# A change to a kernel

A Trainium2 kernel in raw Bass. Each change is traced through the code before it is run; then its result is given, and at the end why.

## The inputs

From the reference program:

~~~python
kernel_name = 'mk_macaron_d1_jaxref_r8_0481f6'
_drawn_inputs = setup_inputs
def setup_inputs(seed: int=0):
    np.random.seed(seed)
    _w = jnp.asarray
    def _L0_attn_setup():
        import jax, jax.numpy as jnp
        import numpy as np
        key = jax.random.key(seed)
        ks = jax.random.split(key, 6)
        B_, S, D, N = (8, 512, 128, 16)
        return {'x': jax.random.normal(ks[0], (B_, S, D), dtype=jnp.float32), 'A': jax.random.normal(ks[1], (N, N), dtype=jnp.float32), 'B': jax.random.normal(ks[2], (D, N), dtype=jnp.float32), 'C': jax.random.normal(ks[3], (N, D), dtype=jnp.float32), 'W_out': jax.random.normal(ks[4], (D, D), dtype=jnp.float32) * 0.02, 'b_out': jax.random.normal(ks[5], (D,), dtype=jnp.float32) * 0.02}
    _L0_attn_in = _L0_attn_setup()
    def _L0_ffn_setup():
        import jax, jax.numpy as jnp
        import numpy as np
        D_IN, D_HID = (128, 512)
        def _ternary(key, shape):
            return jax.random.randint(key, shape, -1, 2).astype(jnp.float32)
        def _tlin(x, w, s):
            return jnp.einsum('bsi,oi->bso', x, w) * s
        key = jax.random.key(seed)
        ks = jax.random.split(key, 12)
        inv = lambda fan: 1.0 / np.sqrt(fan).astype(np.float32)
        return {'x': jax.random.normal(ks[0], (4, 256, D_IN), dtype=jnp.float32), 'w1_w': _ternary(ks[1], (D_HID, D_IN)), 'w1_s': jax.random.uniform(ks[2], (D_HID,), dtype=jnp.float32) * inv(D_IN), 'w2_w': _ternary(ks[3], (D_HID, D_IN)), 'w2_s': jax.random.uniform(ks[4], (D_HID,), dtype=jnp.float32) * inv(D_IN), 'h1_w': _ternary(ks[5], (D_HID, D_HID)), 'h1_s': jax.random.uniform(ks[6], (D_HID,), dtype=jnp.float32) * inv(D_HID), 'h2_w': _ternary(ks[7], (D_HID, D_HID)), 'h2_s': jax.random.uniform(ks[8], (D_HID,), dtype=jnp.float32) * inv(D_HID), 'w3_w': _ternary(ks[9], (D_IN, D_HID)), 'w3_s': jax.random.uniform(ks[10], (D_IN,), dtype=jnp.float32) * inv(D_HID)}
    _L0_ffn_in = _L0_ffn_setup()
    _d = {'L0_attn_x': _L0_attn_in['x'], 'L0_attn_A': _L0_attn_in['A'], 'L0_attn_B': _L0_attn_in['B'], 'L0_attn_C': _L0_attn_in['C'], 'L0_attn_W_out': _L0_attn_in['W_out'], 'L0_attn_b_out': _L0_attn_in['b_out'], 'L0_ffn_w1_w': _L0_ffn_in['w1_w'], 'L0_ffn_w1_s': _L0_ffn_in['w1_s'], 'L0_ffn_w2_w': _L0_ffn_in['w2_w'], 'L0_ffn_w2_s': _L0_ffn_in['w2_s'], 'L0_ffn_h1_w': _L0_ffn_in['h1_w'], 'L0_ffn_h1_s': _L0_ffn_in['h1_s'], 'L0_ffn_h2_w': _L0_ffn_in['h2_w'], 'L0_ffn_h2_s': _L0_ffn_in['h2_s'], 'L0_ffn_w3_w': _L0_ffn_in['w3_w'], 'L0_ffn_w3_s': _L0_ffn_in['w3_s']}
    _x0 = _d['L0_attn_x']
    _d['L0_attn_x'] = jax.random.normal(jax.random.fold_in(jax.random.key(seed), 1), (8, 512, 128), dtype=_x0.dtype)
    del _x0
    return _d
def setup_inputs(seed=0):
    import zlib
    import numpy as np
    out = dict(_drawn_inputs(seed))
    spreads = {}
    factors = {}
    for name, (base, spread) in spreads.items():
        noise = np.random.default_rng([zlib.crc32(name.encode()), seed]).standard_normal(out[name].shape)
        drawn = base * np.exp(spread * noise) if base else spread * noise
        out[name] = jnp.asarray(drawn.astype(out[name].dtype))
    for name, factor in factors.items():
        out[name] = (out[name] * factor).astype(out[name].dtype)
    return out
~~~

## The kernel

This version passes the check below. Parts that the changes do not touch are left out, as marked.

~~~python
from contextlib import ExitStack
import concourse.bass as bass
from concourse import mybir
F32 = mybir.dt.float32
F32R = mybir.dt.float32r
I32 = mybir.dt.int32
U16 = mybir.dt.uint16
ALU = mybir.AluOpType
ACT = mybir.ActivationFunctionType
P = 128
SEQS = 8
LENGTH = 512
STATES = 16
HALVES = 2
SEQH = SEQS // HALVES
# ... lines 16 to 18 left out
CHUNKS = 8
CSTEPS = STEPS // CHUNKS
SCOLS = SEQH * BLOCKS
HCOLS = CSTEPS * SCOLS
N = HALVES * HCOLS
FIRST = 3
SKIP = 1
FIRST_PASS = CHUNKS - FIRST - SKIP
HID = 512
KT = HID // P
# ... lines 29 to 34 stand in the diff
    engine.wait_ge(sem, value)
def build(nc, xT, xtok, w1T, w2T, h1T, h2T, w3T, scales, Ablk, Brep, CTrep, WoutT, ident_d, mask_d, outT):
    with ExitStack() as ctx:
        def sb(name, shape, dt=F32):
            return ctx.enter_context(nc.sbuf_tensor(name, shape, dt))
        def bank(name):
            return ctx.enter_context(nc.psum_tensor(name, [P, N], F32))
        def sem(name):
            return ctx.enter_context(nc.semaphore(name))
# ... lines 44 to 67 left out
        x1c = sb("x1c", [P, N])
        outb = sb("outb", [P, N])
        xnt_f = sb("xnt_f", [P, N])
        xnt_m = sb("xnt_m", [P, N])
        xn2 = sb("xn2", [P, N])
        xb_all = sb("xb_all", [P, CHUNKS * HCOLS])
# ... lines 74 to 77 left out
        s12h = sb("s12h", [P, KT])
        s3h = sb("s3h", [P, 1])
        ident = sb("ident", [P, P])
        mask = sb("mask", [P, 6])
        ones = sb("ones", [P, 1])
# ... lines 83 to 88 stand in the diff
        cw_mix = sb("cw_mix", [P, HALVES, P], F32R)
        part_hi = sb("part_hi", [P, 2, P], F32R)
        part_lo = sb("part_lo", [P, 2, P])
        part_own = sb("part_own", [P, 3, P])
        xt_all = x2_all
        st_f = sb("st_f", [P, QT, 6])
        st_m = sb("st_m", [P, QT, 6])
        mv_f = sb("mv_f", [P, QT, 2])
        mv_m = sb("mv_m", [P, QT, 2])
        ve_f = sb("ve_f", [P, QT])
        ve_m = sb("ve_m", [P, QT])
        rs_f = sb("rs_f", [P, QT])
        rs_m = sb("rs_m", [P, QT])
        nmean = sb("nmean", [P, QT])
        nbias = sb("nbias", [P, QT])
        spare = sb("spare", [P, 1])
        spare_act = sb("spare_act", [P, 1])
        mhalf = sb("mhalf", [P, QT])
        epsc = sb("epsc", [P, QT])
        h = sb("h", [P, HCOLS], F32R)
# ... lines 109 to 115 left out
        MI = bank("MI")
        SC = bank("SC")
        B2 = [F[2], F[0], F[1], F[3]]
        B1 = [(F[4], F[2]), (F[0], F[1]), (F[4], F[2]), (F[1], F[3])]
        B1_START = [(F[4], MI), (SC, FR), (F[1], F[3]), (F[4], MI)]
        B1_NEXT = [(F[4], MI), (SC, FR), (F[4], MI), (SC, F[0])]
# ... lines 122 to 124 left out
        B3_LAST = [SC, FR, F[4], F[0]]
# ... lines 126 to 131 left out
        ld_scan = sem("ld_scan")
# ... lines 133 to 154 left out
        rstd = {k: sem(f"rstd_{k}") for k in "fm"}
        normed = {k: sem(f"normed_{k}") for k in "fm"}
        feat = {k: sem(f"feat_{k}") for k in "fm"}
# ... lines 158 to 164 left out
        th_r = sem("th_r")
        u_r = sem("u_r")
# ... lines 167 to 173 left out
        y2_lo_pool = sem("y2_lo_pool")
        l3_mm = sem("l3_mm")
        y3_hi_r = sem("y3_hi_r")
        y3_lo_dve = sem("y3_lo_dve")
        y3_lo_pool = sem("y3_lo_pool")
# ... lines 179 to 184 stand in the diff
        step_mm = sem("step_mm")
        step_t = sem("step_t")
        step_h = sem("step_h")
        ends_r = sem("ends_r")
        h_ne_r = sem("h_ne_r")
# ... lines 190 to 208 left out
        def l1_banks(g, m, late=False):
            if late:
                return B1_LATE[m]
            if isinstance(g, int) and g <= 1:
                return (B1_START if g == 0 else B1_NEXT)[m]
# ... lines 214 to 219 stand in the diff
            return t.rearrange("p (s b) -> p s b", s=SEQH)
        def slot(c):
            return (c - FIRST) % CHUNKS if isinstance(c, int) else c - FIRST
        @block.tensor
        def _(pe):
            def split_mm(out, layer, k, m, hi, lo, first, last, gen, high=True):
                pairs = ([(w_hi, hi), (w_hi, lo)] if high else []) + ([(w_lo, hi), (w_lo, lo)] if gen else [])
                for i, (w, y) in enumerate(pairs):
                    mm = nc.tensor.matmul(out, wtile(w, layer, k, m), y, start=first and i == 0,
                                          stop=last and i == len(pairs) - 1)
                return mm
            def middle_tokens(mid, att):
                pe.wait_ge(l4_out, mid + 1)
                wait(pe, x2_r, att)
                for q in range(QT):
                    mm = nc.tensor.transpose(MI[:, q * P:(q + 1) * P], x1c[:, q * P:(q + 1) * P], ident[:, :])
                mm.then_inc(tok["m"], 1)
            def front_tokens(g):
                pe.wait_ge(x2_r, g + 1 - CHUNKS)
                wait(pe, xn_lo_r, g)
                wait(pe, y1_r, 4 * g - 2)
                wait(pe, y3_hi_r, 4 * g - 6)
                for q in range(QT):
# ... lines 243 to 249 stand in the diff
                    wait(pe, y3_hi_r, 4 * g - 6)
                for q in range(QT):
                    mm = nc.tensor.transpose(bankt[:, q * P:(q + 1) * P], src[:, q * P:(q + 1) * P], ident[:, :])
                mm.then_inc(feat[kind], 1)
            def layer1(g, m, gen, late=False):
                if m == 0:
                    pe.wait_ge(xn_lo_r, g + 1)
                if isinstance(g, int) and g == 0:
                    if m == 3:
                        pe.wait_ge(y1_r, 1)
                elif isinstance(g, int) and g == 1:
# ... lines 261 to 263 left out
                elif late:
                    if m == 0:
                        wait(pe, y3_hi_r, 4 * g)
                    if m == 2:
                        wait(pe, l4_out, g)
# ... lines 269 to 283 left out
            def layer2(g, m, gen, beside=lambda k: None, ks=range(KT)):
                if m == 0 and ks[0] == 0:
                    if isinstance(g, int) and g == 1:
# ... lines 287 to 291 left out
                if m == 2:
                    wait(pe, l4_out, g)
                for k in ks:
# ... lines 295 to 300 left out
                    mm = split_mm(B2[m][:, :], 2, k, m, y1_hi[:, k, :], y1_lo[:, k, :], k == 0, k == KT - 1, gen)
                    if k == KT - 1:
                        mm.then_inc(l2_mm, 1)
                    beside(k)
            def layer3(g, m, gen, beside=lambda k: None):
                if m == 2:
                    pe.wait_ge(u_r, 4 * g + 7)
                for k in range(KT):
# ... lines 309 to 312 left out
                    mm = split_mm(B3[m][:, :], 3, k, m, y2_hi[:, k, :], y2_lo[:, k, :], k == 0, k == KT - 1, gen)
                    if k == KT - 1:
                        mm.then_inc(l3_mm, 1)
                    beside(k)
            def layer4(g, gen):
                if isinstance(g, int) and g == 0:
                    pe.wait_ge(y3_hi_r, 3)
                else:
                    pe.wait_ge(u_r, 4 * g + 8)
                for k in range(KT):
# ... lines 323 to 327 left out
                    mm = split_mm(B4[:, :], 4, k, 0, y3_hi[:, k, :], y3_lo[:, k, :], k == 0, k == KT - 1, gen)
                mm.then_inc(l4_mm, 1)
            def last_layer3(g, ms, ks, gen):
                for m in ms:
                    for k in ks:
                        if m == 0:
                            pe.wait_ge(y2_lo_pool if k % 2 == 0 else y2_lo_dve, 2 * g + k // 2 + 1)
                        mm = split_mm(B3_LAST[m][:, :], 3, k, m, y2_hi[:, k, :], y2_lo[:, k, :], k == 0, k == KT - 1, gen)
                    if ks[-1] == KT - 1:
                        mm.then_inc(l3_mm, 1)
            def last_layer4(g, r, gen):
                def part(half, ks):
                    cut = slice(half * HCOLS, (half + 1) * HCOLS)
                    for k in ks:
                        mm = split_mm(B4_LAST[half][:, cut], 4, k, 0, y3_hi[:, k, cut], y3_lo[:, k, cut], k == 0, k == KT - 1, gen)
                    return mm
# ... lines 344 to 348 left out
                        pe.wait_ge(y3_lo_dve, (KT - 1) * g + k)
                    part(0, [k])
                    part(1, [k])
                pe.wait_ge(y3_lo_half, r + 1)
# ... lines 353 to 366 stand in the diff
                        pe.wait_ge(mixed, 3)
                    pe.wait_ge(sc_set, n + 1 + SKIP)
                wait(pe, step_h, n * CSTEPS + t)
                if t == 0:
                    states = h_first[:, :] if isinstance(c, int) and c == 0 else h[:, span(CSTEPS - 1)]
                else:
                    states = h[:, span(t - 1)]
                nc.tensor.matmul(SC[:, span(t)], a_mix[:, :], states, start=False, stop=True,
                                 skip_group_check=True).then_inc(step_mm, 1)
            def attention(gb, c):
                pe.wait_ge(step_h, (gb + FIRST_PASS + 1) * CSTEPS)
                wait(pe, x2_r, gb)
                for half in range(HALVES):
                    mm = nc.tensor.matmul(MI[:, half * HCOLS:(half + 1) * HCOLS], cw_mix[:, half, :], h[:, :],
                                          start=True, stop=True)
                mm.then_inc(att_mm, 1)
            def early_turn(g, gen, mid, scan):
                def step(t):
# ... lines 385 to 390 stand in the diff
                    layer2(g, 0, gen, ks=[2])
                    layer4(g - 1, gen)
                    layer2(g, 0, gen, ks=[KT - 1])
                else:
                    layer2(g, 0, gen, lambda k: layer4(g - 1, gen) if k == 2 else None)
                step(0)
                layer2(g, 1, gen)
                middle_tokens(mid, 0)
                step(1)
                layer2(g, 2, gen)
                step(2)
                layer2(g, 3, gen, ks=range(2, KT) if isinstance(g, int) and g == 1 else range(KT))
                step(3)
# ... lines 404 to 410 stand in the diff
                layer3(g, 1, gen)
                step(6)
                layer3(g, 2, gen)
                step(7)
# ... lines 415 to 422 stand in the diff
                    nc.tensor.matmul(SC[:, :], y3_lo[:, 0, 0:P], y3_lo[:, 0, :], start=True, stop=True)
            def first_layer1():
                out = l1_banks(0, 0)
                w = [[wtile(part, layer, 0, 0) for part in (w_hi, w_lo)] for layer in (0, 1)]
# ... lines 427 to 434 left out
                for b in range(2):
                    nc.tensor.matmul(out[b][:, :], w[b][0], xn_lo[:, :], start=False, stop=False)
                    mm = nc.tensor.matmul(out[b][:, :], w[b][1], xn_lo[:, :], start=False, stop=True)
                mm.then_inc(l1_mm, 1)
# ... lines 439 to 449 left out
            def first_layer3(y, gen, *pairs):
                for k, m in pairs:
                    w = wtile(w_hi, 3, k, m)
                    low = y is y2_lo
                    mm = nc.tensor.matmul(B3_FIRST[m][:, :], w, y[:, k, :], start=k == 0 and not low,
                                          stop=k == KT - 1 and low and not gen)
                    if gen:
                        mm = nc.tensor.matmul(B3_FIRST[m][:, :], wtile(w_lo, 3, k, m), y[:, k, :], start=False,
                                              stop=k == KT - 1 and low)
                return mm
            def first_turn(gen):
# ... lines 461 to 500 left out
                to_features("f", xnt_f, FR, 2)
            def middle_turn(g, gen, c):
                mid = g - 1
# ... lines 504 to 518 left out
                middle_tokens(mid, c)
                layer2(g, 2, gen, lambda k: first_pass(3 + k // 2) if k % 2 else None)
                if c > 0:
                    to_features("f", xnt_f, FR, g + 1)
# ... lines 523 to 526 left out
                to_features("m", xnt_m, MI, mid)
                if c == 0:
                    pe.wait_ge(ends_r, 1)
                layer3(g, 0, gen, lambda k: x_times_b(mid) if k == 1 else step(0) if k == KT - 1 else None)
# ... lines 531 to 537 left out
            def last_turn(g, r, gen):
# ... lines 539 to 543 left out
                if isinstance(r, int):
# ... lines 545 to 548 left out
            def turn(k, g, gen, att, scan, joined=True):
                def step(t):
                    if scan is not None:
                        scan_step(scan[0], scan[1], t)
                def opening(i):
                    if att is not None and i == 1:
# ... lines 555 to 565 left out
                to_features("f", xnt_f, FR, g + 1)
# ... lines 567 to 580 left out
            def round_(r, gen):
                gb = r * CHUNKS
                n = gb + FIRST_PASS
                if isinstance(r, int):
                    middle_turn(CHUNKS, gen, 2)
                else:
# ... lines 587 to 593 left out
                    to_features("f", xnt_f, FR, gb + CHUNKS)
# ... lines 595 to 599 left out
                with pe.Fori(2, CHUNKS - 2) as k:
                    turn(k, gb + k + CHUNKS, gen, (gb + k + 1, k + 1), (n + k + 2, k + 2))
                turn(CHUNKS - 2, gb + 2 * CHUNKS - 2, gen, (gb + CHUNKS - 1, CHUNKS - 1), None)
                if isinstance(r, int):
                    pe.wait_ge(h_nes_r, 1)
                    nc.tensor.matmul(MI[0:1, 0:1], h_nes[:, :], ones[:, :], start=True, stop=True).then_inc(agree_mm, 1)
                last_turn(gb + 2 * CHUNKS - 1, r, gen)
            def first_round(gen):
# ... lines 608 to 610 left out
                early_turn(3, gen, 2, (0, FIRST + SKIP))
                with pe.Fori(4, FIRST_PASS + SKIP + 1) as k:
                    early_turn(k, gen, k - 1, (k - 2 - SKIP, k - 2 + FIRST))
# ... lines 614 to 616 left out
            def more_rounds(gen):
                with pe.Fori(1, ROUNDS) as r:
# ... lines 619 to 623 left out
            for q in range(QT):
                if q < QT - 1:
                    pe.wait_ge(normed_first, q + 1)
                else:
                    pe.wait_ge(normed["f"], 1)
                bankt = FR if q < QT // 2 else F[1]
                mm = nc.tensor.transpose(bankt[:, q * P:(q + 1) * P], xnt_f[:, q * P:(q + 1) * P], ident[:, :])
                if q == QT // 2 - 1:
                    mm.then_inc(feat_first, 1)
            mm.then_inc(feat["f"], 1)
# ... lines 634 to 641 left out
            pe.wait_ge(u_r, 2)
            nc.tensor.matmul(SC[:, 0:P], ct[:, :], wout[:, :], start=True, stop=True).then_inc(cw_mm, 1)
            pe.wait_ge(y1_r, 2)
            to_features("f", xnt_f, FR, 1)
# ... lines 646 to 650 left out
            nc.tensor.matmul(SC[0:1, 0:1], ne_sum[:, :], ones[:, :], start=True, stop=True).then_inc(gen_mm, 1)
# ... lines 652 to 666 left out
        def _(dve):
            def statistics(kind, g, tile, st, mv):
                for q in range(QT):
                    i = nc.vector.bn_stats(st[:, q, :], tile[:, q * P:(q + 1) * P])
                i.then_inc(bns[kind], 1)
                dve.wait_ge(bns[kind], g + 1)
                nc.vector.memset(spare[:, :], 0.0)
                for q in range(QT):
                    i = nc.vector.bn_aggr(mv[:, q, :], st[:, q, :])
                i.then_inc(var[kind], 1)
            def first_stats(g):
                if isinstance(g, int) and g == 1:
# ... lines 679 to 685 left out
            def mean_negated(g):
                dve.wait_ge(var["f"], g + 1)
                wait(dve, nbias_r, turned(g))
                nc.vector.tensor_scalar(nmean[:, :], mv_f[:, :, 0], -1.0, None, ALU.mult).then_inc(nmean_r, 1)
            def middle_stats(mid):
                dve.wait_ge(tok["m"], mid + 1)
# ... lines 692 to 702 stand in the diff
            def gate(g, m, late=False):
                dve.wait_ge(th_r, 4 * g + m + 1)
                wait(dve, y1_r, 4 * g + m - 1)
                nc.vector.scalar_tensor_tensor(out=u[:, m % 2, :], in0=th[:, m % 2, :], scalar=1.0,
                                               in1=l1_banks(g, m, late)[0][:, :],
                                               op0=ALU.add, op1=ALU.mult).then_inc(u_r, 1)
            def gated(g, m, late=False):
                dve.wait_ge(u_r, 4 * g + m + 1)
# ... lines 711 to 714 left out
                nc.vector.scalar_tensor_tensor(out=y1[:, m, :], in0=l1_banks(g, m, late)[1][:, :],
                                               scalar=s12h[:, m:m + 1], in1=u[:, m % 2, :],
                                               op0=ALU.mult, op1=ALU.mult).then_inc(y1_r, 1)
# ... lines 718 to 724 left out
            def low1(g):
                dve.wait_ge(y1_hi_r[KT - 1], g + 1)
                nc.vector.tensor_tensor(y1_lo[:, KT - 1, :], y1[:, KT - 1, :], y1_hi[:, KT - 1, :].bitcast(F32),
                                        ALU.subtract).then_inc(y1_lo_last, 1)
            def low(g, k, hi_r, y, y_hi, y_lo, out_sem):
                dve.wait_ge(hi_r, 4 * g + k + 1)
                nc.vector.tensor_tensor(y_lo[:, k, :], y[:, k, :], y_hi[:, k, :].bitcast(F32), ALU.subtract).then_inc(out_sem, 1)
            def layer4(phase, g, c):
                dve.wait_ge(l4_mm, g + 1)
                if phase == 0:
# ... lines 735 to 740 stand in the diff
                    dve.wait_ge(x2_saved, 16 * (gb + 1))
                    wait(dve, out_sem, 16 * gb)
                    res, dst = cols(x2_all, c), outb[:, :]
                nc.vector.scalar_tensor_tensor(out=dst, in0=B4[:, :], scalar=s3h[:, :], in1=res,
                                               op0=ALU.mult, op1=ALU.add).then_inc(l4_out, 1)
            def scan_low(n, t):
                dve.wait_ge(step_t, n * CSTEPS + t + 1)
                nc.vector.tensor_tensor(h[0:64, span(t)], SC[0:64, span(CSTEPS + t)], h[0:64, span(t)].bitcast(F32),
                                        ALU.subtract).then_inc(step_h, 1)
            def attention(gb, c):
# ... lines 751 to 753 left out
                dve.wait_ge(x1_saved, 16 * min(slot(c) + 1, CHUNKS) if isinstance(c, int) else 16 * CHUNKS)
                nc.vector.scalar_tensor_tensor(out=lnin[:, :], in0=MI[:, :], scalar=sc[:, 4 * KT + 1:4 * KT + 2],
# ... lines 756 to 760 left out
            def mix_parts(i):
                if i == 0:
                    dve.wait_ge(parts, 1)
                    dve.wait_ge(cw_ready, 2)
# ... lines 765 to 770 stand in the diff
                                            ALU.mult).then_inc(parts, 1)
            def mix(i):
                dve.wait_ge(parts, 6)
                out = (a_mix[:, :], cw_mix[:, 0, :], cw_mix[:, 1, :])[i]
                nc.vector.scalar_tensor_tensor(out=out, in0=part_lo[:, min(i, 1), :], scalar=mask[:, 2 * i + 1:2 * i + 2],
                                               in1=part_own[:, i, :], op0=ALU.mult, op1=ALU.add).then_inc(mixed, 1)
# ... lines 777 to 789 left out
                gated(g + 1, KT - 1)
                y1_high(g + 1, KT - 1)
                low(g, 3, y3_hi_r, y23, y3_hi, y3_lo, y3_lo_dve)
            def early_turn(g, mid, scan):
                def step(t):
                    if scan is not None and t is not None:
                        scan_low(scan, t)
                    if scan is None and t in (0, 1):
                        mix_parts(t)
                    if scan is None and t == 6:
                        mix(0)
                    if scan is None and t == 7:
                        mix(1)
                        mix(2)
                low1(g)
                xn_low(g + 1)
                layer4(0, g - 1, g - 1)
                step(0)
                first_stats(g + 2)
                mean_negated(g + 2)
                middle_stats(mid)
# ... lines 811 to 817 stand in the diff
                if isinstance(g, int) and g == 1:
                    first_gates(g + 1, lambda t: last_low2() if t == 4 else None, (4, None, None, None))
                else:
                    last_low2()
                    first_gates(g + 1, step, (4, None, 5, None))
                step(6)
                low(g, 1, y3_hi_r, y23, y3_hi, y3_lo, y3_lo_dve)
                step(7)
# ... lines 826 to 831 stand in the diff
                    if c == 0:
                        scan_low(FIRST_PASS - 1, t)
                def step(t):
                    if t is not None:
                        scan_low(FIRST_PASS + c, t)
                if c == 0:
# ... lines 838 to 843 left out
                    middle_stats(mid)
# ... lines 845 to 849 left out
                    normalise("m", mid, MI, mv_m, rs_m, xnt_m)
                    first_pass(7)
                    restart(0)
                else:
# ... lines 854 to 857 left out
                    normalise("f", g + 1, FR, mv_f, rs_f, xnt_f)
                    middle_stats(mid)
                    low(g, 1, y2_hi_r, y23, y2_hi, y2_lo, y2_lo_dve)
                    xn_low(g + 1)
                    normalise("m", mid, MI, mv_m, rs_m, xnt_m)
# ... lines 863 to 873 left out
            def turn(k, g, att, scan, joined=True):
                def step(t):
                    if scan is not None and t is not None:
                        scan_low(scan, t)
                if att is not None:
# ... lines 879 to 885 left out
                normalise("f", g + 1, FR, mv_f, rs_f, xnt_f)
# ... lines 887 to 903 left out
            def last_results(g, r):
                low(g, 1, y3_hi_r, y23, y3_hi, y3_lo, y3_lo_dve)
                low(g, 2, y3_hi_r, y23, y3_hi, y3_lo, y3_lo_dve)
                last_low(slice(0, HCOLS), y3_hi_half, r + 1, y3_lo_half)
                last_low(slice(HCOLS, N), y3_hi_r, 4 * g + 4, y3_lo_dve)
# ... lines 909 to 913 left out
                last_layer4(1, l4_out)
            def last_low(part, ready, value, out_sem):
                dve.wait_ge(ready, value)
                nc.vector.tensor_tensor(y3_lo[:, KT - 1, part], y23[:, KT - 1, part], y3_hi[:, KT - 1, part].bitcast(F32),
                                        ALU.subtract).then_inc(out_sem, 1)
            def last_layer4(half, out_sem):
                cut = slice(half * HCOLS, (half + 1) * HCOLS)
                nc.vector.scalar_tensor_tensor(out=outb[:, cut], in0=B4_LAST[half][:, cut], scalar=s3h[:, :],
                                               in1=cols(x2_all, CHUNKS - 1)[:, cut], op0=ALU.mult, op1=ALU.add).then_inc(out_sem, 1)
# ... lines 923 to 933 left out
            for q in range(QT):
# ... lines 935 to 940 left out
            for q in range(QT):
# ... lines 942 to 944 left out
            nc.vector.tensor_scalar(s1h[:, :], sc[:, 0:KT], 0.5, None, ALU.mult).then_inc(set_up, 1)
            nc.vector.tensor_scalar(s3h[:, :], sc[:, 4 * KT:4 * KT + 1], 0.5, None, ALU.mult).then_inc(set_up, 1)
            dve.wait_ge(set_up, 3)
            nc.vector.tensor_tensor(s12h[:, :], s1h[:, :], sc[:, KT:2 * KT], ALU.mult).then_inc(set_up, 1)
            dve.wait_ge(set_up, 4)
            count(0)
            dve.wait_ge(rstd["f"], 1)
            for q in range(QT):
                nc.vector.tensor_scalar(xnt_f[:, q * P:(q + 1) * P], cols(xt_all, 0)[:, q * P:(q + 1) * P], mv_f[:, q, 0:1],
                                        rs_f[:, q:q + 1], ALU.subtract, ALU.mult).then_inc(normed_first if q < QT - 1 else normed["f"], 1)
            count(1)
            dve.wait_ge(xn_hi_r, 1)
            nc.vector.tensor_tensor(xn_lo[:, 0:N // 2], FR[:, 0:N // 2], xn_hi[:, 0:N // 2].bitcast(F32), ALU.subtract)
            nc.vector.tensor_tensor(xn_lo[:, N // 2:N], F[1][:, N // 2:N], xn_hi[:, N // 2:N].bitcast(F32),
                                    ALU.subtract).then_inc(xn_lo_r, 1)
# ... lines 960 to 975 left out
            nc.vector.tensor_scalar(general[:, :], SC[0:1, 0:1], 0.0, None, ALU.is_gt).then_inc(gen_ready, 1)
            first_stats(2)
            normalise("f", 2, cols(xt_all, 2), mv_f, rs_f, xnt_f)
# ... lines 979 to 989 left out
            nc.vector.tensor_tensor(y1_lo[:, 2, :], y1[:, 2, :], y1_hi[:, 2, :].bitcast(F32), ALU.subtract).then_inc(y1_lo_r, 1)
# ... lines 991 to 997 left out
            with dve.Fori(4, FIRST_PASS + SKIP + 1) as k:
# ... lines 999 to 1001 left out
            def round_(r):
                gb = r * CHUNKS
                if isinstance(r, int):
                    middle_turn(CHUNKS, 2)
                else:
# ... lines 1007 to 1012 left out
                    normalise("f", gb + CHUNKS, FR, mv_f, rs_f, xnt_f)
# ... lines 1014 to 1021 left out
                with dve.Fori(2, CHUNKS - 2) as k:
                    turn(k, gb + k + CHUNKS, (gb + k + 1, k + 1), gb + FIRST_PASS + k + 2)
                if isinstance(r, int):
# ... lines 1025 to 1032 left out
                if isinstance(r, int):
                    dve.wait_ge(agree_mm, 1)
                    nc.vector.tensor_scalar(again[:, :], MI[0:1, 0:1], 0.0, None, ALU.is_gt).then_inc(again_r, 1)
# ... lines 1036 to 1040 left out
            with dve.If_ne(need, 0):
                last_results(2 * CHUNKS - 1, 0)
                with dve.Fori(1, ROUNDS) as r:
# ... lines 1044 to 1048 left out
        def _(act):
            def front(g):
                act.wait_ge(feat["f"], g + 1)
                wait(act, l1_mm, 4 * g)
                nc.scalar.copy(xn_hi[:, :], FR[:, :]).then_inc(xn_hi_r, 1)
            def layer1(g, m, late=False):
                act.wait_ge(l1_mm, 4 * g + m + 1)
                wait(act, u_r, 4 * g + m - 1)
# ... lines 1057 to 1068 left out
            def gelu(g, m, mm, bankt, s, y_hi, y_read, next_mm, hi_r, between):
                act.wait_ge(mm, 4 * g + m + 1)
# ... lines 1071 to 1074 left out
                nc.scalar.activation(y_hi[:, m, :], bankt[:, :], ACT.Gelu, scale=s).then_inc(hi_r, 1)
            def gelu2(g, m, between=lambda: None):
                gelu(g, m, l2_mm, B2[m], sc[:, 2 * KT + m:2 * KT + m + 1], y2_hi,
                     (y3_lo_pool, g) if m == 0 else (y3_lo_dve, (KT - 1) * (g - 1) + m), (l3_mm, 4 * g), y2_hi_r, between)
            def gelu3(g, m, between=lambda: None, banks=B3):
# ... lines 1080 to 1093 stand in the diff
                act.wait_ge(step_h, n * CSTEPS)
                nc.scalar.copy(SC[:, 0:HCOLS], cols(xb_all, c, HCOLS)).then_inc(sc_set, 1)
            def normalise(g, between=lambda: None):
                act.wait_ge(nbias_r, turned(g) + 1)
                wait(act, feat["f"], g)
                for q in range(QT):
                    if q == QT // 2:
                        between()
                    i = nc.scalar.activation(xnt_f[:, q * P:(q + 1) * P], cols(xt_all, g)[:, q * P:(q + 1) * P],
                                             ACT.Identity, bias=nbias[:, q:q + 1], scale=rs_f[:, q:q + 1])
                i.then_inc(normed["f"], 1)
            def early_turn(g, mid, scan):
                def step(t):
                    if scan is not None:
                        scan_step(scan, t)
# ... lines 1109 to 1111 left out
                if isinstance(g, int) and g == 1:
                    gelu2(g, 2)
                    gelu2(g, 3)
                else:
                    normalise(g + 2, lambda: step(2))
                    gelu2(g, 2)
                    step(3)
                    gelu2(g, 3)
                layer1(g + 1, 0)
                layer1(g + 1, 1)
# ... lines 1122 to 1128 stand in the diff
                step(6)
                gelu3(g, 1)
                y1_high(g + 1, 2)
                step(7)
                gelu3(g, 2)
# ... lines 1134 to 1140 stand in the diff
            def middle_turn(g, c):
                mid = g - 1
                def first_pass(t):
                    if c == 0:
                        scan_step(FIRST_PASS - 1, t)
# ... lines 1146 to 1158 left out
                middle_copy(mid)
                keep_xb(mid)
# ... lines 1161 to 1172 left out
            def turn(g, scan):
                def step(t):
                    if scan is not None:
                        scan_step(scan[0], t)
                if scan is not None:
                    inject(scan[0], scan[1])
# ... lines 1179 to 1199 left out
            def last_turn(g, r):
                for m in range(KT):
                    gelu2(g, m)
                if isinstance(r, int):
# ... lines 1204 to 1211 left out
                for part, ready in ((slice(0, HCOLS), y3_hi_half), (slice(HCOLS, N), y3_hi_r)):
# ... lines 1213 to 1227 left out
            act.dma_start(a_raw[:, :], Ablk).then_inc(ld_scan, 16)
            act.dma_start(b_rep[:, :], Brep).then_inc(ld_scan, 16)
            act.dma_start(mask[:, :], mask_d).then_inc(ld_scan, 16)
# ... lines 1231 to 1236 left out
            act.wait_ge(feat["f"], 1)
# ... lines 1238 to 1248 left out
            normalise(1, beside_normalisation)
# ... lines 1250 to 1252 left out
            nc.scalar.copy(cw_rep[:, :], SC[:, 0:P]).then_inc(cw_ready, 1)
            nc.scalar.copy(part_hi[:, 1, :], SC[:, 0:P]).then_inc(cw_ready, 1)
# ... lines 1255 to 1276 left out
            act.wait_ge(ld_scan, 48)
# ... lines 1278 to 1281 left out
            with act.Fori(4, FIRST_PASS + SKIP + 1) as k:
# ... lines 1283 to 1285 left out
            def round_(r):
                gb = r * CHUNKS
                n = gb + FIRST_PASS
                if isinstance(r, int):
# ... lines 1290 to 1301 left out
                with act.Fori(1, CHUNKS - 2) as k:
# ... lines 1303 to 1307 left out
            with act.If_ne(need, 0):
                with act.Fori(1, ROUNDS) as r:
                    round_(r)
        @block.gpsimd
        def _(pool):
            def inverse_std(kind, g, mv, ve, rs):
# ... lines 1314 to 1320 stand in the diff
                wait(pool, l2_mm, 4 * g)
                pool.tensor_tensor(y1_lo[:, m, :], y1[:, m, :], y1_hi[:, m, :].bitcast(F32),
                                   ALU.subtract).then_inc(y1_lo_r if m < KT - 1 else y1_lo_last, 1)
            def low(g, k, hi_r, per, y, y_hi, y_lo, out_sem, free):
                pool.wait_ge(hi_r, 4 * g + k + 1)
                wait(pool, *free)
                pool.tensor_tensor(y_lo[:, k, :], y[:, k, :], y_hi[:, k, :].bitcast(F32), ALU.subtract).then_inc(out_sem, 1)
# ... lines 1328 to 1330 left out
            def bias(g):
                pool.wait_ge(rstd["f"], g + 1)
                pool.wait_ge(nmean_r, turned(g) + 1)
                wait(pool, normed["f"], g)
                pool.tensor_tensor(nbias[:, :], nmean[:, :], rs_f[:, :], ALU.mult).then_inc(nbias_r, 1)
            def early_turn(g, mid):
                inverse_std("f", g + 2, mv_f, ve_f, rs_f)
                bias(g + 2)
                inverse_std("m", mid, mv_m, ve_m, rs_m)
                rest(g, True)
            def middle_turn(g, c):
                if c > 0:
                    inverse_std("f", g + 1, mv_f, ve_f, rs_f)
                inverse_std("m", g - 1, mv_m, ve_m, rs_m)
                rest(g, True)
            def turn(k, g):
                last = isinstance(k, int) and k == CHUNKS - 1
# ... lines 1348 to 1350 left out
            def rest(g, nxt):
                low(g, 0, y2_hi_r, 2, y23, y2_hi, y2_lo, y2_lo_pool, (l3_mm, 4 * g))
                low(g, 2, y2_hi_r, 2, y23, y2_hi, y2_lo, y2_lo_pool, (l3_mm, 4 * g))
                if nxt:
                    layer1(g + 1, range(1))
# ... lines 1356 to 1361 stand in the diff
            pool.wait_ge(ld_w[0], 16)
            pool.wait_ge(ld_w[1], 16)
            pool.wait_ge(w_hi_ready, 2)
            for half in range(2):
                part = [w[:, 0:WOFF[2]].rearrange("p (l n) -> p l n", l=2)[:, :, half * HID // 2:(half + 1) * HID // 2]
                        for w in (w_lo, w_raw, w_hi)]
                pool.tensor_tensor(part[0], part[1], part[2].bitcast(F32), ALU.subtract).then_inc(w_lo1_ready, 1)
# ... lines 1369 to 1373 left out
            with pool.If(is_general != 0):
                pool.wait_ge(w_hi_ready, len(PIECES) - 1)
                pool.wait_ge(w3_hi_ready, 1)
                pool.tensor_tensor(w_lo[:, WOFF[2]:], w_raw[:, WOFF[2]:], w_hi[:, WOFF[2]:].bitcast(F32),
                                   ALU.subtract).then_inc(w_lo_ready, 1)
# ... lines 1379 to 1386 left out
            with pool.Fori(3, FIRST_PASS + SKIP + 1) as k:
# ... lines 1388 to 1390 left out
            def round_(r):
                gb = r * CHUNKS
                if isinstance(r, int):
# ... lines 1394 to 1399 left out
                with pool.Fori(2, CHUNKS - 2) as k:
# ... lines 1401 to 1406 left out
            with pool.If(need != 0):
                with pool.Fori(1, ROUNDS) as r:
                    round_(r)
        @block.sync
        def _(sp):
            for i in range(2):
                sp.dma_start(xt_all[:, i * N // 2:(i + 1) * N // 2], xtok[:, i * N // 2:(i + 1) * N // 2]).then_inc(ld_x0[i], 16)
            for i, (w, lo, hi) in enumerate(((w1T, 0, HID), (w2T, 0, HID), (h1T, 0, HALF), (h1T, HALF, 2 * HALF),
                                             (h2T, 0, HALF), (h2T, HALF, 2 * HALF), (w3T, 0, KT * P))):
                if i == 2:
                    sp.dma_start(cols(xt_all, 1), xtok[:, N:2 * N]).then_inc(ld_x1, 16)
                off, width = PIECES[i]
                sp.dma_start(w_raw[:, off:off + width], w[:, lo:hi]).then_inc(ld_w[i], 16)
            sp.dma_start(xt_all[:, 2 * N:], xtok[:, 2 * N:]).then_inc(ld_x, 16)
            sp.dma_start(x_all[:, :], xT).then_inc(ld_xall, 16)
# ... lines 1422 to 1429 stand in the diff
                    sp.wait_ge(x2_r, gb + c + 1)
                    sp.dma_start(cols(x2_all, c), lnin[:, :]).then_inc(x2_saved, 16)
                    if isinstance(r, int):
                        save_x1(CHUNKS - 2 + c)
                with sp.Fori(0, CHUNKS - 2) as k:
                    sp.wait_ge(x2_r, gb + k + 3)
                    sp.dma_start(cols(x2_all, k + 2), lnin[:, :]).then_inc(x2_saved, 16)
                    sp.wait_ge(l4_out, gb + k + CHUNKS + 1)
                    sp.dma_start(outT[:, bass.ds(k * N, N)], outb[:, :]).then_inc(out_sem, 16)
                k = CHUNKS - 2
                sp.wait_ge(l4_out, gb + k + CHUNKS + 1)
                sp.dma_start(outT[:, k * N:(k + 1) * N], outb[:, :]).then_inc(out_sem, 16)
                k = CHUNKS - 1
                if isinstance(r, int):
                    sp.wait_ge(again_r, 1)
                    sp.reg_load(need, again[0:1, 0:1])
                sp.wait_ge(l4_out_half, r + 1)
                sp.dma_start(outT[:, k * N:k * N + HCOLS], outb[:, 0:HCOLS]).then_inc(out_half, 16)
                sp.wait_ge(l4_out, gb + k + CHUNKS + 1)
                sp.dma_start(outT[:, k * N + HCOLS:(k + 1) * N], outb[:, HCOLS:N]).then_inc(out_sem, 16)
            need = sp.alloc_register("need_sp")
            round_(0)
            with sp.If_ne(need, 0):
                with sp.Fori(1, ROUNDS) as r:
                    round_(r)
                sp.wait_ge(out_sem, 16 * CHUNKS * ROUNDS)
                sp.wait_ge(out_half, 16 * ROUNDS)
            with sp.If_eq(need, 0):
                sp.wait_ge(out_sem, 16 * CHUNKS)
                sp.wait_ge(out_half, 16)
def kernel(**inputs):
# ... lines 1461 to 1467 left out
    x = np.roll(v["attn_x"].reshape(HALVES, SEQH, BLOCKS, CHUNKS, CSTEPS, P), -FIRST, axis=3).transpose(3, 0, 4, 1, 2, 5)
    ablk = np.zeros((2, HALVES, 2, STATES, 2, HALVES, 2, STATES), np.float32)
    for half in range(HALVES):
        ablk[:, half, :, :, :, half, :, :] = v["attn_A"].T[:, None, None, :]
    own = np.kron(np.eye(2), np.ones((STATES, 1)))
    half_own = [np.kron(np.ones((2, 1)), np.kron(np.eye(HALVES)[:, half:half + 1], own)) for half in range(HALVES)]
    arrays = {
        "xT": np.ascontiguousarray(x.transpose(5, 0, 1, 2, 3, 4)).reshape(P, -1),
        "xtok": np.ascontiguousarray(x.reshape(CHUNKS, QT, P, P).transpose(2, 0, 1, 3)).reshape(P, -1),
# ... lines 1477 to 1485 left out
        "mask": np.concatenate([np.tile(own, (2 * HALVES, 1))] + half_own, axis=1).astype(np.float32),
    }
    nc = _bacc.Bacc("TRN2", target_bir_lowering=False, num_devices=1)
    args = [nc.dram_tensor(f"in_{n}", a.shape, _mybir.dt.from_np(a.dtype), kind="ExternalInput").ap()
            for n, a in arrays.items()]
    out = nc.dram_tensor("out", (P, CHUNKS * N), F32, kind="ExternalOutput").ap()
    build(nc, *args, out)
    r = _run(nc, [{f"in_{n}": a for n, a in arrays.items()}], core_ids=[0])
    o = np.asarray(r.results[0]["out"]).reshape(P, CHUNKS, HALVES, CSTEPS, SEQH, BLOCKS)
    return np.ascontiguousarray(o.transpose(2, 4, 5, 1, 3, 0)).reshape(SEQS, LENGTH, P)
~~~

## The check

Each version is built for the chip and then run in the instruction-level simulator with its race detector on. The run must end, and the outputs must be finite and agree with the reference within bounds. A version can fail by a data race, a semaphore race, a deadlock, NaN or inf, wrong values, a read of memory that it has not written, or a refusal by the build. The simulator fills memory that was never written with NaN and refuses most reads of bytes that still belong to an earlier tile.

## Change 1, to the kernel above

~~~diff
--- before.py
+++ after.py
@@ -29,6 +29,7 @@
 QT = N // P
 EPS = 1e-5
 WARM = 19
+SCALED = CHUNKS - FIRST
 def wait(engine, sem, value):
     if isinstance(value, int) and value <= 0:
         return
@@ -83,6 +84,10 @@
         a_raw = sb("a_raw", [P, P])
         a_mix = sb("a_mix", [P, P], F32R)
         b_rep = sb("b_rep", [P, 2 * STATES])
+        b_cent = sb("b_cent", [P, 2 * STATES])
+        averages = sb("averages", [P, P])
+        rs_row = nc.dram_tensor("rs_row", (QT, P), F32)
+        rs_rep = sb("rs_rep", [P, HCOLS])
         ct = sb("ct", [P, P])
         wout = sb("wout", [P, P])
         cw_rep = sb("cw_rep", [P, P])
@@ -179,6 +184,12 @@
         l4_mm = sem("l4_mm")
         l4_out = sem("l4_out")
         x1_saved = sem("x1_saved")
+        av_set = sem("av_set")
+        b_mean_mm = sem("b_mean_mm")
+        b_cent_r = sem("b_cent_r")
+        rs_saved = sem("rs_saved")
+        rs_spread = sem("rs_spread")
+        xb_scaled = sem("xb_scaled")
         xn2_r = sem("xn2_r")
         xb_mm = sem("xb_mm")
         sc_set = sem("sc_set")
@@ -214,6 +225,8 @@
             return B1[m]
         def turned(g):
             return 0 if isinstance(g, int) and g <= 1 else g - 2
+        def through_t(kind, g):
+            return g if kind == "f" else g - SCALED
         def span(t):
             return slice(t * SCOLS, (t + 1) * SCOLS)
         def by_seq(t):
@@ -243,7 +256,7 @@
                     mm = nc.tensor.transpose(FR[:, q * P:(q + 1) * P], lnin[:, q * P:(q + 1) * P], ident[:, :])
                 mm.then_inc(tok["f"], 1)
             def to_features(kind, src, bankt, g):
-                pe.wait_ge(normed[kind], g + 1)
+                pe.wait_ge(normed[kind], through_t(kind, g) + 1)
                 if kind == "f" and not (isinstance(g, int) and g <= 1):
                     wait(pe, xn_lo_r, g)
                     wait(pe, y1_r, 4 * g - 2)
@@ -353,14 +366,22 @@
                 part(0, [KT - 1]).then_inc(l4_mm_half, 1)
                 pe.wait_ge(y3_lo_dve, (KT - 1) * (g + 1))
                 part(1, [KT - 1]).then_inc(l4_mm, 1)
-            def x_times_b(c):
-                pe.wait_ge(xn2_r, c + 1)
+            def x_times_b(c, scaled=False):
+                if scaled:
+                    pe.wait_ge(l4_out, c + 1)
+                else:
+                    pe.wait_ge(xn2_r, c - SCALED + 1)
                 wait(pe, step_h, (c - SKIP) * CSTEPS)
+                b, src = (b_cent, x1c) if scaled else (b_rep, xn2)
                 for j in range(2 * HALVES):
                     half = j % HALVES
-                    mm = nc.tensor.matmul(SC[j * 2 * STATES:(j + 1) * 2 * STATES, 0:HCOLS], b_rep[:, :],
-                                          xn2[:, half * HCOLS:(half + 1) * HCOLS], start=True, stop=True)
+                    mm = nc.tensor.matmul(SC[j * 2 * STATES:(j + 1) * 2 * STATES, 0:HCOLS], b[:, :],
+                                          src[:, half * HCOLS:(half + 1) * HCOLS], start=True, stop=True)
                 mm.then_inc(xb_mm, 1)
+            def b_mean():
+                pe.wait_ge(ld_scan, 48)
+                pe.wait_ge(av_set, 1)
+                nc.tensor.matmul(SC[:, 0:2 * STATES], averages[:, :], b_rep[:, :], start=True, stop=True).then_inc(b_mean_mm, 1)
             def scan_step(n, c, t):
                 if t == 0:
                     if isinstance(n, int) and n == 0:
@@ -385,6 +406,7 @@
                     if scan is not None:
                         scan_step(scan[0], scan[1], t)
                 if isinstance(g, int) and g == 1:
+                    b_mean()
                     layer2(g, 0, gen, ks=range(2))
                     pe.wait_ge(y3_hi_r, KT)
                     layer2(g, 3, gen, ks=range(2))
@@ -404,7 +426,6 @@
                 layer1(g + 1, 0, gen)
                 layer1(g + 1, 1, gen)
                 step(4)
-                to_features("m", xnt_m, MI, mid)
                 layer3(g, 0, gen)
                 step(5)
                 layer1(g + 1, 2, gen)
@@ -415,8 +436,8 @@
                 layer1(g + 1, 3, gen)
                 layer3(g, 3, gen)
                 if isinstance(mid, int) and mid == 0:
-                    pe.wait_ge(ld_scan, 48)
-                x_times_b(mid)
+                    pe.wait_ge(b_cent_r, 1)
+                x_times_b(mid, True)
                 to_features("f", xnt_f, FR, g + 2)
             def zeros(n):
                 for _ in range(n):
@@ -692,11 +713,15 @@
                 statistics("m", mid, MI, st_m, mv_m)
             def normalise(kind, g, bankt, mv, rs, out):
                 dve.wait_ge(rstd[kind], g + 1)
-                wait(dve, feat[kind], g)
+                wait(dve, feat[kind], through_t(kind, g))
                 for q in range(QT):
                     i = nc.vector.tensor_scalar(out[:, q * P:(q + 1) * P], bankt[:, q * P:(q + 1) * P],
                                                 mv[:, q, 0:1], rs[:, q:q + 1], ALU.subtract, ALU.mult)
                 i.then_inc(normed[kind], 1)
+            def scale_xb(c):
+                dve.wait_ge(xb_mm, c + 1)
+                dve.wait_ge(rs_spread, 64 * (c + 1))
+                nc.vector.tensor_tensor(SC[:, 0:HCOLS], SC[:, 0:HCOLS], rs_rep[:, :], ALU.mult).then_inc(xb_scaled, 1)
             def xn_low(g):
                 dve.wait_ge(xn_hi_r, g + 1)
                 nc.vector.tensor_tensor(xn_lo[:, :], FR[:, :], xn_hi[:, :].bitcast(F32), ALU.subtract).then_inc(xn_lo_r, 1)
@@ -735,6 +760,7 @@
                     dve.wait_ge(ld_xall, 16)
                     wait(dve, x1_saved, 16 * g)
                     wait(dve, tok["m"], g)
+                    wait(dve, xb_mm, min(g, SCALED) if isinstance(g, int) else g)
                     res, dst = cols(x_all, c), x1c[:, :]
                 else:
                     gb = g - CHUNKS
@@ -765,6 +791,8 @@
                     for i, raw in enumerate((a_raw, cw_rep)):
                         nc.vector.tensor_tensor(part_lo[:, i, :], raw[:, :], part_hi[:, i, :].bitcast(F32), ALU.subtract).then_inc(parts, 1)
                     return
+                dve.wait_ge(b_mean_mm, 1)
+                nc.vector.tensor_tensor(b_cent[:, :], b_rep[:, :], SC[:, 0:2 * STATES], ALU.subtract).then_inc(b_cent_r, 1)
                 dve.wait_ge(ld_scan, 48)
                 for i in range(3):
                     nc.vector.tensor_scalar(part_own[:, i, :], part_hi[:, min(i, 1), :].bitcast(F32), mask[:, 2 * i:2 * i + 1], None,
@@ -811,7 +839,6 @@
                 step(1)
                 low(g, 1, y2_hi_r, y23, y2_hi, y2_lo, y2_lo_dve)
                 step(2)
-                normalise("m", mid, MI, mv_m, rs_m, xnt_m)
                 step(3)
                 def last_low2():
                     low(g, 3, y2_hi_r, y23, y2_hi, y2_lo, y2_lo_dve)
@@ -826,6 +853,7 @@
                 low(g, 2, y3_hi_r, y23, y3_hi, y3_lo, y3_lo_dve)
                 gate(g + 1, KT - 1)
                 end_turn(g)
+                scale_xb(mid)
             def middle_turn(g, c):
                 mid = g - 1
                 def first_pass(t):
@@ -1080,14 +1108,17 @@
                 gelu(g, m, l3_mm, banks[m], sc[:, 3 * KT + m:3 * KT + m + 1], y3_hi,
                      (y2_lo_pool if m % 2 == 0 else y2_lo_dve, 2 * g + m // 2 + 1), (l4_mm, g), y3_hi_r, between)
             def middle_copy(c):
-                act.wait_ge(feat["m"], c + 1)
+                act.wait_ge(feat["m"], c - SCALED + 1)
                 nc.scalar.copy(xn2[:, :], MI[:, :]).then_inc(xn2_r, 1)
             def scan_step(n, t):
                 act.wait_ge(step_mm, n * CSTEPS + t + 1)
                 nc.scalar.activation(h[:, span(t)], SC[:, span(t)], ACT.Tanh)
                 nc.scalar.activation(SC[0:64, span(CSTEPS + t)], SC[0:64, span(t)], ACT.Tanh).then_inc(step_t, 1)
-            def keep_xb(c):
-                act.wait_ge(xb_mm, c + 1)
+            def keep_xb(c, scaled=False):
+                if scaled:
+                    act.wait_ge(xb_scaled, c + 1)
+                else:
+                    act.wait_ge(xb_mm, c + 1)
                 place = (c + FIRST) % CHUNKS if isinstance(c, int) else c + FIRST
                 nc.scalar.copy(cols(xb_all, place, HCOLS), SC[:, 0:HCOLS]).then_inc(sc_set, 1)
             def inject(n, c):
@@ -1122,7 +1153,6 @@
                 if isinstance(g, int) and g == 1:
                     normalise(g + 2)
                 step(4)
-                middle_copy(mid)
                 step(5)
                 gelu3(g, 0, lambda: layer1(g + 1, 2))
                 y1_high(g + 1, 1)
@@ -1134,7 +1164,7 @@
                 layer1(g + 1, 3)
                 gelu3(g, 3)
                 front(g + 2)
-                keep_xb(mid)
+                keep_xb(mid, True)
             def first_and_gate(g, step):
                 step(1)
                 layer1(g + 1, 2)
@@ -1314,7 +1344,10 @@
                 pool.wait_ge(var[kind], g + 1)
                 pool.tensor_tensor(ve[:, :], mv[:, :, 1], epsc[:, :], ALU.add).then_inc(veps[kind], 1)
                 pool.wait_ge(veps[kind], g + 1)
-                wait(pool, normed[kind], g)
+                if kind == "f" or isinstance(g, int) and g > SCALED:
+                    wait(pool, normed[kind], through_t(kind, g))
+                if kind == "m":
+                    wait(pool, rs_saved, 16 * (min(g, SCALED) if isinstance(g, int) else g))
                 pool.tensor_tensor(rs[:, :], ve[:, :], mhalf[:, :], ALU.pow).then_inc(rstd[kind], 1)
             def low1(g, m):
                 pool.wait_ge(y1_hi_r[m], g + 1)
@@ -1356,6 +1389,7 @@
                 low(g, 0, y3_hi_r, 2, y23, y3_hi, y3_lo, y3_lo_pool, (l4_mm, g))
                 if nxt:
                     layer1(g + 1, range(1, KT - 1))
+            pool.memset(averages[:, :], 1.0 / P).then_inc(av_set, 1)
             pool.wait_ge(set_up, 1)
             inverse_std("f", 0, mv_f, ve_f, rs_f)
             pool.wait_ge(normed["f"], 1)
@@ -1422,8 +1456,18 @@
             def save_x1(k):
                 sp.wait_ge(l4_out, k + 1)
                 sp.dma_start(cols(x_all, k), x1c[:, :]).then_inc(x1_saved, 16)
-            with sp.Fori(0, CHUNKS - 2) as k:
+            with sp.Fori(0, SCALED) as k:
                 save_x1(k)
+                sp.wait_ge(rstd["m"], k + 1)
+                with nc.allow_non_contiguous_dma(reason="a column of four values a partition"):
+                    sp.dma_start(rs_row.rearrange("q p -> p q"), rs_m[:, :]).then_inc(rs_saved, 16)
+                sp.wait_ge(rs_saved, 16 * (k + 1))
+                wait(sp, xb_scaled, k)
+                for j in range(2 * HALVES):
+                    half = rs_row[(j % HALVES) * (QT // HALVES):(j % HALVES + 1) * (QT // HALVES), :]
+                    sp.dma_start(rs_rep[j * 2 * STATES:(j + 1) * 2 * STATES, :],
+                                 half.rearrange("q p -> (q p)").partition_broadcast(2 * STATES)).then_inc(rs_spread, 16)
+            save_x1(SCALED)
             def round_(r):
                 gb = r * CHUNKS
                 for c in range(2):
~~~

### Trace

1. The hunks in order.
 - New constant `SCALED = CHUNKS - FIRST` = 5.
 - New SBUF `b_cent` [128,32], `averages` [128,128], `rs_rep` [128,HCOLS], and DRAM `rs_row` (QT,P).
 - Six new semaphores, and `through_t`, which shifts the "m" counts by 5.
 - `to_features` uses the shifted count.
 - `x_times_b` gets a scaled form: `b_cent` times `x1c`, waiting on `l4_out`.
 - `b_mean` writes `SC[:, 0:32]` and runs first in PE's early turn 1.
 - The early turn loses `to_features("m")`, and its `x_times_b` is now scaled.
 - DVE `normalise` waits on the shifted count; new `scale_xb` multiplies SC in place by `rs_rep`.
 - DVE `layer4` phase 0 waits on `xb_mm`; `mix_parts(1)` computes `b_cent` from SC.
 - The early turn loses `normalise("m")` and gains `scale_xb(mid)`.
 - ACT `middle_copy` and `keep_xb` change their waits, and the early `middle_copy` goes.
 - Pool waits on `rs_saved`, and memsets `averages`.
 - SP stores `rs_m` to DRAM and spreads it over `rs_rep`, five trips, then `save_x1(SCALED)`.

2. Algebra. The normalised product is rs·(x − mean)·B, which equals rs·(x·(B − column mean of B)). `averages` holds 1/128 everywhere, so `b_mean` puts each column's mean of `b_rep` on all 128 partitions. `b_rep` is loaded (`ld_scan` 48) and `averages` is written (`av_set` 1) before it. The formula is sound.

3. Does the spread put each factor in its place? `rs_m[p,q]` goes to `rs_row[q,p]`. Slice j takes half j % 2, so QT/2 rows, flattened q-major, onto partitions 32j to 32j+31. `x_times_b` writes partitions 32j from half j % 2. These agree, and QT·P = N makes half a tile HCOLS columns.

4. Semaphores of the SP loop. At k=0: `x1_saved` 16, `rstd["m"]` 1, `rs_saved` 16, then four DMAs bring `rs_spread` to 64. DVE waits for 64·(0+1), the full total. At k=1 the four DMAs first wait `xb_scaled` ≥ 1, so `rs_rep` has been read; that trip's store to `rs_row` follows `save_x1(1)`, whose `l4_out` 2 is raised by DVE after `scale_xb(0)`. At k=4, `rs_spread` reaches 320. Only full totals are waited for, as the Trainium skill's DMA page demands. No cycle appears there: from the SP loop `scale_xb(k)` needs only the factors of mid k, and those need `middle_stats(k)` earlier in the same turn.

5. Counts at the boundary. Early turns run g=1..5, mid 0..4, five scaled ones. The middle turns have mid 5, 6, 7. At mid 5, `through_t` gives 0, so `to_features` waits `normed` 1, `middle_copy` waits `feat` 1 and `x_times_b` waits `xn2_r` 1. Pool's rs_m overwrite at mid 5 waits `rs_saved` 80. `save_x1` still covers 0..5, then 6 and 7. These close.

6. MI without the removed waits. `middle_tokens(mid+1)` waits `l4_out` mid+2, which DVE raises in its next turn, after `statistics` has itself waited on `bns`. The earlier MI reads are finished. `x1c` is guarded by the added `xb_mm` wait, `x1_saved` and `tok["m"]`.

7. What lives in SC when `b_mean` runs? `B1_NEXT = [..., (SC, F[0])]` and `l1_banks(1, 3)` selects it. Layer 1 of chunk 1, m=3, therefore leaves its first product in SC. `gate(1, 3)` reads it as `l1_banks(g, m, late)[0]`, raising `u_r` to 8.

8. Does PE know that this read is done? `b_mean()` is the first call of early turn 1, and waits only `ld_scan` 48 and `av_set` 1. Both come from a load and a Pool memset that say nothing of `gate(1, 3)`. The call just before, `to_features("f", xnt_f, FR, 2)`, waits `normed["f"]` 3, `xn_lo_r` 2, `y1_r` 6 and `y3_hi_r` 2. `y1_r` 6 means `gated(1, 1)`; it does not reach `u_r` 8. The next waits that would show it, such as those for the last y1 slice of `layer2(1, ...)`, stand after `b_mean`. `layer4(0)` stands after `b_mean`, and its first wait is `y3_hi_r` 3, not `u_r`, so turn 1 was not previously relying on `u_r` 8 at its start.

9. Could an earlier PE wait in `first_turn` cover it? Lines 461 to 500 are left out, so that cannot be excluded. On the printed lines nothing orders the PE write to `SC[:, 0:32]` after DVE's read of SC. The write also has `start=True` in a bank whose 128 partitions DVE reads; the PSUM page of the Trainium skill says a TensorE write and a VectorE read of one bank and quadrant at once raise a collision, with wrong data.

10. A second place: `mix_parts(1)`. DVE's `step` calls it whenever `scan is None` and t is 1. PE's scans start at g=3 with n=0, so turn 2 has no scan to follow; a non-None value there would call `scan_low`. The DVE calls for g=1 and g=2 are left out, but if both carry None, `mix_parts(1)` runs again in turn 2. Its wait `b_mean_mm` 1 already holds, and `SC[:, 0:32]` then holds chunk 0's scaled product instead of the mean. `b_cent` would become wrong for mid 1 onward. That read would also meet ACT's `keep_xb(0)`, which copies the same bank after `front(3)`; DVE has seen only `xn_hi_r` by then, which ACT raises before `keep_xb`.

11. Legality. `scale_xb` has one PSUM input and fp32 PSUM output; the Pool memset is SBUF; DMAs touch SBUF and DRAM. `b_cent` has one PSUM input. `x_times_b(0)` waits `b_cent_r` 1 before reading it. These close.

12. Weighing. The counts, the spread and the chunk boundary hold. SC's use in turn 1 does not: the bank still serves `gate(1, 3)` while `b_mean` has no wait on it, and turn 2 offers a second unordered meeting in the same bank. A repeated `mix_parts(1)` would also give wrong values, but an unordered bank access is met earlier. A data race in SC is the forecast, with wrong values next; the uncertainty is in the unprinted part of `first_turn`.

Verdict before the run: it fails with a data race (chance of passing: 24 in 100).

### Result

The version failed with a data race.

~~~text
PsumBankConflict: PSUM bank conflict (core 0): Activation READ(SC) and the earlier PE WRITE(SC) both use PSUM bank 7, partitions 0-31, and nothing orders them: the earlier instruction is PE instruction #146 and engine Activation is only synchronized with PE instructions through #141.
Prior Instruction I-263 :  PE Matmult wait:S[av_set]>=1 out=[dt.float32@SC_set:[[512, 128], [1, 32]]] in=[dt.float32@b_rep_set:[[32, 128], [1, 32]], dt.float32@averages_set:[[128, 128], [1, 128]]] start_tensor_calc=True stop_tensor_calc=True tile_size=(128, 128) tile_position=(0, 0)  update:S[b_mean_mm]++1
Current Instruction I-10126 : ACT Activation wait:S[u_r]>=6 out=[dt.float32@th_set+512:[[1024, 128], [1, 512]]] in=[dt.float32@SC_set:[[512, 128], [1, 512]], 0, dt.float32@s1h_set+3:[[4, 128], [1, 1]], 0] func=ActivationFunctionType.Tanh  update:S[th_r]++1
~~~

## Trying a fix

Steps 7 and 8: I-263 is `b_mean`; I-10126 is ACT's tanh of `l1_banks(1, 3)`, feeding the gate. A wait for `u_r` 8 covers both readers; beside the last y1 slice it adds no cycle. Step 10's likely repeat is cured by tying `b_cent` to turn 1.

~~~diff
--- before.py
+++ after.py
@@ -382,4 +382,5 @@
                 pe.wait_ge(ld_scan, 48)
                 pe.wait_ge(av_set, 1)
+                pe.wait_ge(u_r, 8)
                 nc.tensor.matmul(SC[:, 0:2 * STATES], averages[:, :], b_rep[:, :], start=True, stop=True).then_inc(b_mean_mm, 1)
             def scan_step(n, c, t):
@@ -407,5 +408,4 @@
                         scan_step(scan[0], scan[1], t)
                 if isinstance(g, int) and g == 1:
-                    b_mean()
                     layer2(g, 0, gen, ks=range(2))
                     pe.wait_ge(y3_hi_r, KT)
@@ -414,4 +414,5 @@
                     layer4(g - 1, gen)
                     layer2(g, 0, gen, ks=[KT - 1])
+                    b_mean()
                 else:
                     layer2(g, 0, gen, lambda k: layer4(g - 1, gen) if k == 2 else None)
@@ -792,6 +793,4 @@
                         nc.vector.tensor_tensor(part_lo[:, i, :], raw[:, :], part_hi[:, i, :].bitcast(F32), ALU.subtract).then_inc(parts, 1)
                     return
-                dve.wait_ge(b_mean_mm, 1)
-                nc.vector.tensor_tensor(b_cent[:, :], b_rep[:, :], SC[:, 0:2 * STATES], ALU.subtract).then_inc(b_cent_r, 1)
                 dve.wait_ge(ld_scan, 48)
                 for i in range(3):
@@ -823,4 +822,7 @@
                     if scan is not None and t is not None:
                         scan_low(scan, t)
+                    if isinstance(g, int) and g == 1 and t == 1:
+                        dve.wait_ge(b_mean_mm, 1)
+                        nc.vector.tensor_tensor(b_cent[:, :], b_rep[:, :], SC[:, 0:2 * STATES], ALU.subtract).then_inc(b_cent_r, 1)
                     if scan is None and t in (0, 1):
                         mix_parts(t)
~~~

`u_r` 8 comes from `gate(1, 3)`, which itself waits for `th_r` 8, so PE writes SC only after both reads. `b_mean` still precedes `middle_tokens(0)`, which DVE needs before `step(1)`, so no cycle appears. `b_cent` is written once. The remaining risk is a second fault in SC, or an ordering that the removed normalisation used to give; the printed waits seem to cover those, so a pass is likelier. Chance of passing: 77 in 100.

The patched version passed the check.

The run confirms that the blamed pair in SC is now ordered and that no further fault shows in the check; the patched version was not run on a chip. The patch cures the fault and keeps the whole change, giving up only `b_mean`'s place at the head of turn 1. The wait, the move and the `b_cent` hunk were not tested apart; that hunk rests on left-out DVE calls, so step 10's repeat stays unproven.

## Why change 1 failed

The rule is the checker's: two engines' accesses to one PSUM bank and quadrant need an order between them. The Trainium skill's PSUM page says a TensorE write meeting a ScalarE read in one bank and quadrant raises `PSUM_COLLISION` and spoils data, so on a chip the result would be spoiled when the two overlap (not run). A write that lands early also replaces 32 columns before they are read.

Before the change, PE's first printed write to SC in turn 1 was `x_times_b(mid)` at its end, after all of that turn's layer 2.

The trace in hindsight. The forecast was right. Steps 7 and 8 decided it, and they hold: chunk 1's m=3 product is in SC and `b_mean` waits on none of its readers. Step 7 names DVE's `gate(1, 3)`, while the message names the ACT Tanh before it; the PE write and the missing order are the same.

Step 8's placing of the layer-2 waits rests on left-out lines. The result settles step 9's doubt: no unprinted wait in `first_turn` covers the write.

Step 10's second fault rests on left-out DVE calls and no run showed it. In the patched version `b_cent` is computed only under `g == 1`, so it cannot occur there for `b_cent`, whether or not `mix_parts` is called again in turn 2.

To carry over. When a new matmul borrows a PSUM bank between turns, look up which earlier product the bank tables still place there, and check that PE's write is ordered after every reader, for instance by a wait on that reader's semaphore or on one raised by an instruction that itself waits for it, counting the ScalarE read as well as the VectorE one.
